# A change to a kernel

A Trainium2 kernel in raw Bass. Each change is traced through the code before it is run; then its result is given, and at the end why.

## The inputs

From the reference program:

~~~python
kernel_name = 'mk_seq_postln_d1_jaxref_r2_a62a91'
~~~

The reference program's inputs, by name, type and shape:

~~~text
L0_attn_x: float32 [4, 2048, 512]
L0_attn_fwd_log_real: float32 [128]
L0_attn_fwd_imag: float32 [128]
L0_attn_fwd_B_real: float32 [128, 512]
L0_attn_fwd_B_imag: float32 [128, 512]
L0_attn_fwd_C_real: float32 [512, 128]
L0_attn_fwd_C_imag: float32 [512, 128]
L0_attn_fwd_D: float32 [512]
L0_attn_fwd_log_Delta: float32 [128]
L0_attn_bwd_log_real: float32 [128]
L0_attn_bwd_imag: float32 [128]
L0_attn_bwd_B_real: float32 [128, 512]
L0_attn_bwd_B_imag: float32 [128, 512]
L0_attn_bwd_C_real: float32 [512, 128]
L0_attn_bwd_C_imag: float32 [512, 128]
L0_attn_bwd_D: float32 [512]
L0_attn_bwd_log_Delta: float32 [128]
L0_ffn_weight: float32 [512, 512]
~~~

## The kernel

This version passes the check below. Parts that the changes do not touch are left out, as marked.

~~~python
import concourse.bass as bass
from concourse import mybir
from collections import namedtuple
from contextlib import ExitStack
import numpy as np
P = 128
NB, L, H = 4, 2048, 512
T = 512
NK = L // T
HB = H // P
TB = T // P
EPS = 1e-5
LAM_MIN = 1e-6
MAGIC = 12582912.0
TWO_PI = 2 * np.pi
PI_1 = float(np.float32(6.28125))
PI_2 = float(np.float32(TWO_PI - PI_1))
PI_3 = float(np.float32(TWO_PI - PI_1 - PI_2))
PI_DOWN = float(np.nextafter(np.float32(np.pi), np.float32(0)))
F_, B_ = 0, 1
ORDER = (0, 3, 1, 2)
SCANS = (((0, 0), (1, 3), (0, 1), (0, 2)),
         ((1, 1), (0, 3), (1, 0), (0, 2)))
TAIL = ((NB - 1, 1, B_), (NB - 1, 3, F_), (NB - 1, 0, B_))
Half = namedtuple("Half", "visit scan")
def plan():
    halves = []
    for b in range(NB):
        for i in range(NK):
            for d in (F_, B_):
                back, c = SCANS[d][i]
                halves.append(Half((b, ORDER[i], d), (b - back, c, d) if b >= back else None))
    return halves + [Half(None, s) for s in TAIL]
HALVES = plan()
NV = 2 * NB * NK
SCANNED = [h.scan for h in HALVES if h.scan]
NUMBER = {s: n for n, s in enumerate(SCANNED)}
AT = {s: q for q, s in enumerate(h.scan for h in HALVES) if s}
def live(q):
    return HALVES[q].visit is not None and HALVES[q].visit == HALVES[q].scan
def opens(s):
    b, c, d = s
    return NUMBER[s] < NUMBER[(b, c, 1 - d)]
def chunks_by_end():
    out, at = [], 0
    for s in SCANNED:
        if not opens(s):
            at = max(at + 2, AT[s] + 3)
            out.append((s[0], s[1], at))
    return out
FEEDS = chunks_by_end()
PAIRS = {}
# ... lines 53 to 55 left out
END = max(PAIRS)
FEED_OF = {(b_, c_): f_ for f_, (b_, c_, _) in enumerate(FEEDS)}
def slots(spans, n):
    out, held = {}, [-1] * n
    before = {}
    who = [None] * n
    for key, begin, end in spans:
        i = min((k for k in range(n) if held[k] < begin), key=lambda k: held[k])
        out[key], before[key] = i, who[i]
        held[i], who[i] = end, key
    return out, before
V_SLOT, V_BEFORE = slots([(HALVES[q].visit, q, AT[HALVES[q].visit]) for q in range(NV) if not live(q)], 4)
NG = 5
G_SLOT, G_BEFORE = slots([((s[0], s[1]), AT[s] + 1, FEEDS[FEED_OF[(s[0], s[1])]][2])
                          for s in SCANNED if opens(s)], NG)
SECONDS = [s for s in SCANNED if not opens(s)]
SECOND = {s: k for k, s in enumerate(SECONDS)}
FIRST_B = min(n for n, s in enumerate(SCANNED) if s[2] == B_)
SECOND_OF = {s[0:2]: s for s in SECONDS}
W = 2 * P
LEAD = min(PAIRS)
TAIL_AT = NV - 1
ALONE = len(HALVES) + 1
Y_AT = {n: AT[s] + 1 for n, s in enumerate(SCANNED)}
Y_AT[0], Y_AT[2] = 3, 6
Y_OF = {q: n for n, q in Y_AT.items()}
def feed_set(q):
    if q <= TAIL_AT:
        return 2
    if q < ALONE:
        return 0 if (q - TAIL_AT) % 2 else 2
    return (1, 0, 2)[(q - ALONE) % 3]
STEP_OF = {p: q for q, p in PAIRS.items()}
SET_BEFORE = {}
for p_ in sorted(STEP_OF):
    SET_BEFORE[p_] = max((o for o in range(p_) if feed_set(STEP_OF[o]) == feed_set(STEP_OF[p_])), default=None)
def feed_bank(pf, pu, pair, k):
    i = feed_set(STEP_OF[pair])
    return pf[:, k, :] if i == 2 else pu[:, i, k, :]
def scan_banks(q):
    if q > TAIL_AT:
        return 1
    d = HALVES[q].scan[2]
    return 1 - d if beside(q) else d
def beside(q):
    return LEAD <= q <= TAIL_AT and not live(q)
def build(nc, x_d, bt_d, ct_d, wt_d, d_d, par_d, out_d):
    f32, f32r = mybir.dt.float32, mybir.dt.float32r
    ALU = mybir.AluOpType
    ACT = mybir.ActivationFunctionType
    ctx = ExitStack()
    with ctx:
        def sb(name, shape, dt=f32):
            return ctx.enter_context(nc.sbuf_tensor(name, [P] + shape, dt))
        def sem(name):
            return ctx.enter_context(nc.semaphore(name))
        x_a = sb("x_a", [HB, T])
        x_b = sb("x_b", [2, HB, T])
        x_hi = sb("x_hi", [HB, T], f32r)
        x_lo = sb("x_lo", [HB, T], f32r)
        bt_hi = sb("bt_hi", [HB, 4, P], f32r)
        bt_lo = sb("bt_lo", [HB, 4, P], f32r)
        ct_hi = sb("ct_hi", [4, H], f32r)
        ct_lo = sb("ct_lo", [4, H], f32r)
# ... lines 120 to 150 left out
        pu = ctx.enter_context(nc.psum_tensor("pu", [P, 2, 2, T], f32))
        py = ctx.enter_context(nc.psum_tensor("py", [P, 2, T], f32))
        pf = ctx.enter_context(nc.psum_tensor("pf", [P, 2, T], f32))
# ... lines 154 to 170 left out
        u_done = sem("u_done")
        in_products, rotated = sem("in_products"), sem("rotated")
        scanned, out_products = sem("scanned"), sem("out_products")
        st_ready, carried = sem("st_ready"), sem("carried")
        st_hi_ready, st_lo_ready = sem("st_hi_ready"), sem("st_lo_ready")
        seeded, y_done, gelu_ready, added = sem("seeded"), sem("y_done"), sem("gelu_ready"), sem("added")
# ... lines 177 to 184 left out
        phase = g[:, 0, :, :].rearrange("p (d c) t -> p d c t", d=2)
        bt_raw = g[:, 1, :, :].rearrange("p h (c q) -> p h c q", c=4)
        ct_raw = g[:, 2, :, :]
        wt_raw = g[:, 3, :, :]
# ... lines 189 to 193 left out
        log_re_delta, lambda_im = par[:, 0:4], par[:, 4:6]
        exps = sb("exps", [4])
        minus_re, delta = exps[:, 0:2], exps[:, 2:4]
        e_const = sb("e_const", [4])
        pairs = sb("pairs", [13, 2])
        (exponent, theta, turns, th_lo, lam_re, lam_im, is_small, keep, modulus, temp, lr, li,
         first_cos) = (pairs[:, i, :] for i in range(13))
        first_phase = sb("first_phase", [2, 2])
        first_sin = sb("first_sin", [2])
        gain = sb("gain", [3, 2])
        abs_sum, half_scale = sb("abs_sum", [1]), sb("half_scale", [1])
        minus_half_scale = sb("minus_half_scale", [1])
        def scan_of(q):
            return HALVES[q].scan if 0 <= q < len(HALVES) else None
        x_hi_2, x_lo_2 = (t[:, :, :, :].rearrange("p s h w -> p (s h w)").rearrange("p (h t) -> p h t", h=HB)
                          for t in (s_hi, s_lo))
        SECOND_HOME = (2, 4)
        def x_raw(i):
            return x_b[:, i, :, :] if i < 2 else x_a[:, :, :]
        def x_split(i):
            return (x_hi_2, x_lo_2) if i in SECOND_HOME else (x_hi[:, :, :], x_lo[:, :, :])
        def visit_before(i):
            return max((k for k in range(1, i) if (k in SECOND_HOME) == (i in SECOND_HOME)), default=None)
        def part(i, e):
            return 2 * (i - 1) + e + 1
        def splits(q):
            if q < LEAD:
                return {0: 2, 2: 3, 6: 4, 8: 5}.get(q)
            return (q + 1) // 2 if q % 2 and q + 1 < NV and (q + 1) // 2 > (LEAD - 1) // 2 + 1 else None
        block = ctx.enter_context(nc.Block())
        @block.sync
        def _(sp):
            def load_for_visit(i):
                b, k = divmod(i, NK)
                for e in range(2):
                    if i > 2:
                        sp.wait_ge(x_lo_ready, part(i - 1, e))
                    h = slice(2 * e, 2 * e + 2)
                    sp.dma_start(x_raw(i)[:, h, :], x_d[NK * b + ORDER[k], :, h, :])\
                      .then_inc(x_first[i][e] if i < 2 else xa_loaded[e], 16)
            def load_for_scan(n):
                b, c, _ = SCANNED[n]
                if n == 2:
                    sp.wait_ge(u_done, 2)
                if n == 3:
                    sp.wait_ge(x_lo_ready, part(1, 1))
                if n >= 2:
                    sp.wait_ge(seeded, HB * (n - 1))
                    if opens(SCANNED[n - 2]):
                        sp.wait_ge(added, 2 * (n - 1))
                sp.dma_start(x_b[:, n % 2, :, :], x_d[NK * b + c]).then_inc(xb_loaded[n % 2], 16)
            def store(pair):
                f, half = divmod(pair, 2)
                b, c, _ = FEEDS[f]
                for k in range(2):
                    t = 2 * half + k
                    if pair == PAIRS[END] and k == 1:
                        sp.wait_ge(last_ready, 1)
                    else:
                        sp.wait_ge(final_ready, 2 * pair + k + 1)
                    sp.dma_start(out_d[NK * b + c, P * t:P * t + P, :], res[:, t, :]).then_inc(stored[t], 16)
            sp.dma_start(par[:, :], par_d).then_inc(par_loaded, 16)
            sp.dma_start(bt_raw[:, :, 0:2, :], bt_d[:, :, 0:2, :]).then_inc(bt_loaded[F_], 16)
            load_for_visit(0)
            sp.dma_start(bt_raw[:, :, 2:4, :], bt_d[:, :, 2:4, :]).then_inc(bt_loaded[B_], 16)
            sp.dma_start(ct_raw, ct_d).then_inc(out_weights_loaded, 16)
            sp.dma_start(d_sb[:, :, :], d_d).then_inc(out_weights_loaded, 16)
            load_for_visit(1)
            sp.dma_start(wt_raw, wt_d).then_inc(wt_loaded, 16)
            load_for_visit(2)
            for q in range(END + 1):
                if scan_of(q) and q <= TAIL_AT and NUMBER[scan_of(q)] >= 2:
                    load_for_scan(NUMBER[scan_of(q)])
                if scan_of(q + 1) and q >= TAIL_AT:
                    load_for_scan(NUMBER[scan_of(q + 1)])
                if splits(q) and splits(q) + 1 < NB * NK:
                    load_for_visit(splits(q) + 1)
                if q in PAIRS:
                    store(PAIRS[q])
            for t in range(TB):
                sp.wait_ge(stored[t], 16 * len(FEEDS))
        @block.tensor
        def _(pe):
            def u_products(q, blocks):
                i, d = divmod(q, 2)
                hi, lo = x_split(i)
                if blocks[0] == 0:
                    if q >= 2:
                        pe.wait_ge(rotated, q - 1)
                        if scan_of(q - 2) and not beside(q - 2):
                            pe.wait_ge(st_ready, NUMBER[scan_of(q - 2)] + 1)
                        if beside(q - 1):
                            pe.wait_ge(st_ready, NUMBER[scan_of(q - 1)] + 1)
                    if i == 1:
                        pe.wait_ge(bt_hi_ready, d + 1)
                for h in blocks:
                    e = h // 2
                    if i == 0:
                        if h == 0:
                            pe.wait_ge(bt_loaded[d], 16)
                        if d == F_ and h % 2 == 0:
                            pe.wait_ge(x_first[0][e], 16)
                        for c in range(2):
                            mm = nc.tensor.matmul(pu[:, d, c, :], bt_raw[:, h, 2 * d + c, :], x_raw(0)[:, h, :],
                                                  start=(h == 0), stop=(h == HB - 1))
                        continue
                    if d == F_ and h % 2 == 0:
                        pe.wait_ge(x_hi_ready, part(i, e))
                    for c in range(2):
                        nc.tensor.matmul(pu[:, d, c, :], bt_hi[:, h, 2 * d + c, :], hi[:, h, :],
                                         start=(h == 0), stop=False)
                    if i == 1 and h == 0:
                        pe.wait_ge(bt_lo_ready, d + 1)
                    for c in range(2):
                        nc.tensor.matmul(pu[:, d, c, :], bt_lo[:, h, 2 * d + c, :], hi[:, h, :],
                                         start=False, stop=False)
                    if d == F_ and h % 2 == 0:
                        pe.wait_ge(x_lo_ready, part(i, e))
                    for c in range(2):
                        mm = nc.tensor.matmul(pu[:, d, c, :], bt_hi[:, h, 2 * d + c, :], lo[:, h, :],
                                              start=False, stop=(h == HB - 1))
                    if d == B_ and h == 1:
                        mm.then_inc(x_used, 1)
                if blocks[-1] == HB - 1:
                    mm.then_inc(u_done, 1)
            def y_products(n, e):
                d = SCANNED[n][2]
                if n == 0 and e == 0:
                    pe.wait_ge(ct_hi_ready, 1)
                    pe.wait_ge(ct_lo_ready, 1)
                if n == FIRST_B and e == 0:
                    pe.wait_ge(ct_hi_ready, 2)
                    pe.wait_ge(ct_lo_ready, 2)
                pe.wait_ge(st_hi_ready, n + 1)
                for k in range(2):
                    h = 2 * e + k
                    pe.wait_ge(seeded, HB * n + h + 1)
                    for c in range(2):
                        nc.tensor.matmul(py[:, k, :], ct_hi[:, 2 * d + c, P * h:P * h + P], st_hi[:, c, :],
                                         start=False, stop=False, skip_group_check=True)
                        nc.tensor.matmul(py[:, k, :], ct_lo[:, 2 * d + c, P * h:P * h + P], st_hi[:, c, :],
                                         start=False, stop=False, skip_group_check=True)
                pe.wait_ge(st_lo_ready, n + 1)
                for k in range(2):
                    h = 2 * e + k
                    for c in range(2):
                        mm = nc.tensor.matmul(py[:, k, :], ct_hi[:, 2 * d + c, P * h:P * h + P], st_lo[:, c, :],
                                              start=False, stop=(c == 1), skip_group_check=True)
                mm.then_inc(y_done, 1)
            def transposes(pair):
                pe.wait_ge(r_ready, pair + 1)
                if pair == 0:
                    pe.wait_ge(ident_ready, 2)
                    pe.wait_ge(wc_ready, HB)
                before = SET_BEFORE[pair]
                if before is not None:
                    pe.wait_ge(final_ready, 2 * before + 2)
                elif feed_set(STEP_OF[pair]) < 2:
                    last = max(q for q in range(STEP_OF[pair]) if scan_of(q)
                               and scan_banks(q) == feed_set(STEP_OF[pair]))
                    pe.wait_ge(st_ready, NUMBER[scan_of(last)] + 1)
                for k in range(2):
                    bank = feed_bank(pf, pu, pair, k)
                    for h in range(HB):
                        mm = nc.tensor.matmul(bank[:, P * h:P * h + P], r[:, h, P * k:P * k + P], ident[:, :],
                                              start=(h == 0), stop=False, is_transpose=True, skip_group_check=True)
                    mm.then_inc(t_done, 1)
            def feed_forward(pair, k):
                bank = feed_bank(pf, pu, pair, k)
                if k == 0:
                    pe.wait_ge(s_hi_ready, pair + 1)
                if pair > PAIRS[TAIL_AT]:
                    pe.wait_ge(r_stats, 2 * (pair - PAIRS[TAIL_AT]) - 1 + k)
                else:
                    pe.wait_ge(summed_up, 2 * pair + k + 1)
                for h in range(HB):
                    nc.tensor.matmul(bank, s_hi[:, pair % 2, h, P * k:P * k + P], wc[:, h, :],
                                     start=False, stop=False, skip_group_check=True)
                if k == 0:
                    pe.wait_ge(s_lo_ready, pair + 1)
                for h in range(HB):
                    mm = nc.tensor.matmul(bank, s_lo[:, pair % 2, h, P * k:P * k + P], wc[:, h, :],
                                          start=False, stop=(h == HB - 1), skip_group_check=True)
                mm.then_inc(ff_done, 1)
            def warm_up():
                pe.wait_ge(over_h_ready, 1)
                for _ in range(20):
                    nc.tensor.matmul(pf[:, 1, 0:P], over_h[:, :], over_h[:, :], start=True, stop=True)
            def prime():
                pe.wait_ge(bt_hi_ready, 1)
                for k in range(2):
                    nc.tensor.matmul(py[:, k, :], bt_hi[:, 0, 0, :], bt_hi[:, 0:2, 0:2, :], start=True, stop=True)\
                      .then_inc(primed, 1)
            def mean_setup():
                pe.wait_ge(abs_sums, 1)
                pe.wait_ge(over_h_ready, 1)
                nc.tensor.matmul(pf[:, 0, 0:1], over_h[:, :], abs_sum[:, :], start=True, stop=True)\
                  .then_inc(mean_abs, 1)
            def row_means_setup():
                pe.wait_ge(ternary_ready, 1)
                for h in range(HB):
                    mm = nc.tensor.matmul(pf[:, 1, :], over_h[:, :], ternary[:, h, :],
                                          start=(h == 0), stop=(h == HB - 1))
                mm.then_inc(row_means, 1)
            first, second, whole = range(0, 2), range(2, HB), range(HB)
            warm_up()
            u_products(0, whole)
            for q in range(LEAD):
                n = Y_OF.get(q)
                if n is None:
                    u_products(q + 1, whole)
                else:
                    u_products(q + 1, first)
                    y_products(n, 0)
                    u_products(q + 1, second)
                    y_products(n, 1)
                if q == 0:
                    prime()
                if q == 1:
                    mean_setup()
                if q == 6:
                    row_means_setup()
            for q in range(LEAD, TAIL_AT):
                transposes(PAIRS[q])
                y_products(Y_OF[q], 0)
                feed_forward(PAIRS[q], 0)
                feed_forward(PAIRS[q], 1)
                y_products(Y_OF[q], 1)
                u_products(q + 1, whole)
            transposes(PAIRS[TAIL_AT])
            for q in range(TAIL_AT, ALONE):
                y_products(Y_OF[q], 0)
                feed_forward(PAIRS[q], 0)
# ... lines 427 to 435 left out
        def _(act):
            def weights_high(d):
                act.wait_ge(bt_loaded[d], 16)
                c = slice(2 * d, 2 * d + 2)
                nc.scalar.activation(bt_hi[:, :, c, :], bt_raw[:, :, c, :], ACT.Copy).then_inc(bt_hi_ready, 1)
            def first_turn():
                act.wait_ge(theta_ready, 1)
                nc.scalar.activation(first_sin[:, :], first_phase[:, 0, :], ACT.Sin)
                nc.scalar.activation(first_cos, first_phase[:, 1, :], ACT.Sin, scale=-1.0).then_inc(first_sincos, 1)
            def tables(d):
                act.wait_ge(phase_ready, d + 1)
                nc.scalar.activation(tab[:, d, 1, :], phase[:, d, 0, :], ACT.Sin)
                nc.scalar.activation(tab[:, d, 0, :], phase[:, d, 1, :], ACT.Sin, scale=-1.0).then_inc(sincos_ready, 1)
            def out_weights_parts(d):
                act.wait_ge(out_weights_loaded, 32)
                act.wait_ge(gain_ready, 1)
                part = ct_part[d]
                for i, (c, f) in enumerate(((0, 0), (0, 1), (1, 1), (1, 2))):
                    op = nc.scalar.activation(part[:, i, :], ct_raw[:, 2 * d + c, :], ACT.Identity,
                                              scale=gain[:, f, d:d + 1])
                op.then_inc(ct_scaled, 1)
            def out_weights_high(d):
                act.wait_ge(ct_turned, d + 1)
                c = slice(2 * d, 2 * d + 2)
                nc.scalar.activation(ct_hi[:, c, :], ct_raw[:, c, :], ACT.Copy).then_inc(ct_hi_ready, 1)
            def abs_setup():
                act.wait_ge(wt_loaded, 16)
                act.wait_ge(sincos_ready, 2)
                nc.scalar.activation(g[:, 0, :, :], wt_raw, ACT.Abs, accum_out=abs_sum[:, :]).then_inc(abs_sums, 1)
            def x_high(i, e):
                if i < 2:
                    act.wait_ge(x_first[i][e], 16)
                else:
                    act.wait_ge(xa_loaded[e], 16 * (i - 1))
                last = visit_before(i)
                if last is not None and e == 0:
                    act.wait_ge(x_used, last)
                elif last is not None:
                    act.wait_ge(u_done, 2 * last + 2)
                h = slice(2 * e, 2 * e + 2)
                nc.scalar.activation(x_split(i)[0][:, h, :], x_raw(i)[:, h, :], ACT.Copy).then_inc(x_hi_ready, 1)
            def states_high(n):
                if n:
                    act.wait_ge(y_done, 2 * n)
                act.wait_ge(st_ready, n + 1)
                nc.scalar.activation(st_hi[:, :, :], st[:, :, :], ACT.Copy).then_inc(st_hi_ready, 1)
                b, _, d = SCANNED[n]
                edge = T - 1 if d == F_ else 0
                nc.scalar.activation(carry[:, d, b % 2, :], st[:, :, edge], ACT.Copy).then_inc(carried, 1)
            def seeds(n, e):
                d = SCANNED[n][2]
                if n < 2:
                    act.wait_ge(x_first[n][0], 16)
                    act.wait_ge(x_first[n][1], 16)
                else:
                    act.wait_ge(xb_loaded[n % 2], 16 * (n // 2))
                if n == 0 and e == 0:
                    act.wait_ge(primed, 2)
                    act.wait_ge(out_weights_loaded, 32)
                else:
                    act.wait_ge(gelu_ready, 2 * n + e)
                for k in range(2):
                    h = 2 * e + k
                    nc.scalar.activation(py[:, k, :], x_b[:, n % 2, h, :], ACT.Identity,
                                         scale=d_sb[:, d, h:h + 1]).then_inc(seeded, 1)
            def gelu(n, e):
                s = SCANNED[n]
                key = s[0:2]
                if opens(s):
                    before = G_BEFORE[key]
                    if e == 0 and before is not None:
                        act.wait_ge(s_lo_ready, 2 * FEED_OF[before] + 2)
                        act.wait_ge(r_ready, 2 * FEED_OF[before] + 2)
                    elif e == 0 and G_SLOT[key] >= 3:
                        act.wait_ge(ternary_ready, 1)
                    dst = g[:, G_SLOT[key], 2 * e:2 * e + 2, :]
                else:
                    if SECOND[s]:
                        act.wait_ge(added, 2 * NUMBER[SECONDS[SECOND[s] - 1]] + e + 1)
                    dst = g2[:, e, :, :]
                act.wait_ge(y_done, 2 * n + e + 1)
                nc.scalar.activation(dst, py[:, :, :], ACT.Gelu).then_inc(gelu_ready, 1)
            def summed(pair):
                f, e = divmod(pair, 2)
                key = FEEDS[f][0:2]
                act.wait_ge(added, 2 * NUMBER[SECOND_OF[key]] + 2)
                return g[:, G_SLOT[key], :, W * e:W * e + W]
            def scaled(pair):
                if pair == 0:
                    act.wait_ge(scale_ready, 1)
                else:
                    act.wait_ge(t_done, 2 * pair)
                nc.scalar.activation(r[:, :, :], summed(pair), ACT.Identity, scale=inv_scale[:, 0:1]).then_inc(r_ready, 1)
            def high(pair):
                if pair >= 2:
                    act.wait_ge(ff_done, 2 * (pair - 1))
                else:
                    act.wait_ge(u_done, 2 * SECOND_HOME[-1] + 2)
                nc.scalar.activation(s_hi[:, pair % 2, :, :], summed(pair), ACT.Copy).then_inc(s_hi_ready, 1)
            def sums(pair):
# ... lines 536 to 539 left out
                for k in range(2):
                    tile = 2 * pair + k
                    act.wait_ge(t_done, tile + 1)
                    nc.scalar.activation(square[:, k, :], feed_bank(pf, pu, pair, k), ACT.Square,
                                         accum_out=square_sum[:, k:k + 1]).then_inc(squared, 1)
                    nc.scalar.activation(copied[:, k, :], feed_bank(pf, pu, pair, k), ACT.Copy,
                                         accum_out=plain_sum[:, pair % 2, k:k + 1]).then_inc(summed_up, 1)
                act.wait_ge(squared, 2 * pair + 2)
# ... lines 548 to 550 left out
            def final(pair):
                act.wait_ge(shift_ready, pair + 1)
                for k in range(1 if pair == PAIRS[END] else 2):
                    tile = 2 * pair + k
                    if tile >= TB:
                        act.wait_ge(stored[tile % TB], 16 * (tile // TB))
                    nc.scalar.activation(res[:, tile % TB, :], feed_bank(pf, pu, pair, k), ACT.Identity,
                                         bias=shift[:, k:k + 1], scale=rstd[:, k:k + 1]).then_inc(final_ready, 1)
            first_turn()
            weights_high(F_)
            weights_high(B_)
            tables(F_)
            tables(B_)
            x_high(1, 0)
            x_high(1, 1)
            out_weights_parts(F_)
            out_weights_parts(B_)
            abs_setup()
            out_weights_high(F_)
            for q in range(LEAD):
                n = Y_OF.get(q)
                if n is not None:
                    gelu(n, 0)
                    seeds(n, 1)
                if splits(q):
                    x_high(splits(q), 0)
                    x_high(splits(q), 1)
                if scan_of(q):
                    states_high(NUMBER[scan_of(q)])
                if n is not None:
                    gelu(n, 1)
                if q == 0:
                    seeds(0, 0)
                elif q + 1 in Y_OF and Y_OF[q + 1]:
                    seeds(Y_OF[q + 1], 0)
                if q == 1:
                    out_weights_high(B_)
            scaled(PAIRS[LEAD])
            high(PAIRS[LEAD])
            for q in range(LEAD, TAIL_AT + 1):
                n = Y_OF[q]
                if splits(q):
                    x_high(splits(q), 0)
                sums(PAIRS[q])
                gelu(n, 0)
                seeds(n, 1)
                if splits(q):
                    x_high(splits(q), 1)
                scaled(PAIRS[q + 1])
                high(PAIRS[q + 1])
                states_high(n + 1)
                gelu(n, 1)
                seeds(n + 1, 0)
                final(PAIRS[q])
            for q in range(TAIL_AT + 1, ALONE):
# ... lines 606 to 612 left out
                gelu(n, 1)
                if scan_of(q):
                    seeds(n + 1, 0)
                    states_high(n + 1)
            scaled(PAIRS[ALONE + 1])
            for q in range(ALONE, END + 1):
# ... lines 619 to 625 left out
        def _(pool):
            count = [0]
            def link(ins):
                count[0] += 1
                ins.then_inc(pool_step, 1)
                pool.wait_ge(pool_step, count[0])
# ... lines 632 to 636 left out
            def tt(out, a, b_, op):
                link(nc.gpsimd.tensor_tensor(out, a, b_, op))
            def ts(out, a, s1, s2, op1, op2=None):
                link(nc.gpsimd.tensor_scalar(out, a, s1, s2, op1, op2) if op2 else
                     nc.gpsimd.tensor_scalar(out, a, s1, s2, op1))
            def constants_setup():
                nc.gpsimd.memset(ident[:, :], 0.0).then_inc(ident_ready, 1)
                pool.wait_ge(ident_ready, 1)
                nc.gpsimd.affine_select(out=ident[:, :], in_=ident[:, :], compare_op=ALU.not_equal, fill=1.0,
                                        base=0, pattern=[[-1, P]], channel_multiplier=1).then_inc(ident_ready, 1)
# ... lines 647 to 660 left out
            def decay_setup():
                pool.wait_ge(exponent_ready, 1)
                nc.gpsimd.tensor_tensor(rho[:, :], e_const[:, 0:2], exponent, ALU.pow).then_inc(decay_ready, 1)
# ... lines 664 to 680 left out
            def weights_low(d):
                pool.wait_ge(bt_hi_ready, d + 1)
                c = slice(2 * d, 2 * d + 2)
                nc.gpsimd.tensor_tensor(bt_lo[:, :, c, :], bt_raw[:, :, c, :], bt_hi[:, :, c, :].bitcast(f32),
                                        ALU.subtract).then_inc(bt_lo_ready, 1)
            def out_weights_low(d):
                pool.wait_ge(ct_hi_ready, d + 1)
                c = slice(2 * d, 2 * d + 2)
                nc.gpsimd.tensor_tensor(ct_lo[:, c, :], ct_raw[:, c, :], ct_hi[:, c, :].bitcast(f32),
                                        ALU.subtract).then_inc(ct_lo_ready, 1)
            def x_low(i, e):
                pool.wait_ge(x_hi_ready, part(i, e))
                h = slice(2 * e, 2 * e + 2)
                hi, lo = x_split(i)
                nc.gpsimd.tensor_tensor(lo[:, h, :], x_raw(i)[:, h, :], hi[:, h, :].bitcast(f32),
                                        ALU.subtract).then_inc(x_lo_ready, 1)
            def out_weights_turn(d):
                pool.wait_ge(ct_scaled, d + 1)
                nc.gpsimd.tensor_tensor(ct_raw[:, 2 * d:2 * d + 2, :], ct_part[d][:, 0:2, :], ct_part[d][:, 2:4, :],
                                        ALU.add).then_inc(ct_turned, 1)
            def states_low(n):
                pool.wait_ge(st_hi_ready, n + 1)
                nc.gpsimd.tensor_tensor(st_lo[:, :, :], st[:, :, :], st_hi[:, :, :].bitcast(f32),
                                        ALU.subtract).then_inc(st_lo_ready, 1)
            def norm_factors(pair):
                pool.wait_ge(var_ready, pair + 1)
                if pair:
                    pool.wait_ge(final_ready, 2 * pair)
                nc.gpsimd.tensor_tensor(rstd[:, :], var[:, :], minus_half[:, :], ALU.pow).then_inc(rstd_ready, 1)
                pool.wait_ge(rstd_ready, pair + 1)
                nc.gpsimd.tensor_tensor(shift[:, :], neg_mean[:, :], rstd[:, :], ALU.mult).then_inc(shift_ready, 1)
            def sum_low(pair):
                f, e = divmod(pair, 2)
                pool.wait_ge(s_hi_ready, pair + 1)
                nc.gpsimd.tensor_tensor(s_lo[:, pair % 2, :, :], g[:, G_SLOT[FEEDS[f][0:2]], :, W * e:W * e + W],
                                        s_hi[:, pair % 2, :, :].bitcast(f32), ALU.subtract).then_inc(s_lo_ready, 1)
            def add(n, e):
                s = SCANNED[n]
                h = slice(2 * e, 2 * e + 2)
                total = g[:, G_SLOT[s[0:2]], h, :]
                pool.wait_ge(gelu_ready, 2 * n + e + 1)
                if opens(s):
                    other = x_b[:, n % 2, h, :]
                else:
                    pool.wait_ge(added, 2 * NUMBER[(s[0], s[1], 1 - s[2])] + e + 1)
                    other = g2[:, e, :, :]
                nc.gpsimd.tensor_tensor(total, total, other, ALU.add).then_inc(added, 1)
            decay_setup()
            modulus_setup()
            gain_setup()
            pool.wait_ge(phase_ready, 2)
            weights_low(F_)
            weights_low(B_)
            x_low(1, 0)
            x_low(1, 1)
            out_weights_turn(F_)
            constants_setup()
            out_weights_turn(B_)
            for q in range(LEAD):
                n = Y_OF.get(q)
                if n is not None:
                    add(n, 0)
                if splits(q):
                    x_low(splits(q), 0)
                    x_low(splits(q), 1)
                if scan_of(q):
                    states_low(NUMBER[scan_of(q)])
                if n is not None:
                    add(n, 1)
                if q == 0:
                    out_weights_low(F_)
                if q == 1:
                    out_weights_low(B_)
            sum_low(PAIRS[LEAD])
            for q in range(LEAD, ALONE):
                n = Y_OF[q]
                if splits(q):
                    x_low(splits(q), 0)
                add(n, 0)
                if splits(q):
                    x_low(splits(q), 1)
                sum_low(PAIRS[q + 1])
                if q <= TAIL_AT:
                    norm_factors(PAIRS[q])
                if scan_of(q):
                    states_low(n + 1)
                if q > TAIL_AT:
                    norm_factors(PAIRS[q])
# ... lines 769 to 774 left out
        def _(dve):
            count = [0]
            def link(ins):
                count[0] += 1
                ins.then_inc(setup_step, 1)
                dve.wait_ge(setup_step, count[0])
            V = nc.vector
            def tables_setup():
# ... lines 783 to 803 left out
                link(V.tensor_tensor(th_lo, theta, th_hi[:, :].bitcast(f32), ALU.subtract))
                for d in (F_, B_):
                    ph, q = phase[:, d, 0, :], phase[:, d, 1, :]
                    link(V.tensor_scalar(ph, jv[:, d, :], th_hi[:, d:d + 1].bitcast(f32), None, ALU.mult))
# ... lines 808 to 811 left out
                    link(V.scalar_tensor_tensor(out=ph, in0=jv[:, d, :], scalar=th_lo[:, d:d + 1], in1=ph,
                                                op0=ALU.mult, op1=ALU.add))
                    link(V.tensor_scalar(ph, ph, PI_DOWN, -PI_DOWN, ALU.min, ALU.max))
                    link(V.scalar_tensor_tensor(out=q, in0=ph, scalar=-1.0, in1=ph, op0=ALU.mult, op1=ALU.max))
                    V.tensor_scalar(q, q, float(np.pi / 2), None, ALU.subtract).then_inc(phase_ready, 1)
                    if d == F_:
                        dve.wait_ge(modulus_ready, 1)
                        V.reciprocal(modulus, modulus).then_inc(inverse_ready, 1)
            def thresholds_setup():
                dve.wait_ge(mean_abs, 1)
                link(V.tensor_scalar(scale[:, :], pf[:, 0, 0:1], 1.0 / H, EPS, ALU.mult, ALU.max))
                link(V.tensor_scalar(half_scale[:, :], scale[:, :], 0.5, None, ALU.mult))
                link(V.tensor_scalar(minus_half_scale[:, :], scale[:, :], -0.5, None, ALU.mult))
                link(V.reciprocal(inv_scale[:, :], scale[:, :]))
                V.tensor_scalar(eps_2[:, :], inv_scale[:, :], inv_scale[:, 0:1], EPS * EPS, ALU.mult, ALU.mult)\
                 .then_inc(scale_ready, 1)
            def ternary_setup():
                link(V.tensor_scalar(below, wt_raw, minus_half_scale[:, :], None, ALU.is_lt))
                V.scalar_tensor_tensor(out=ternary, in0=wt_raw, scalar=half_scale[:, 0:1], in1=below,
                                       op0=ALU.is_gt, op1=ALU.subtract).then_inc(ternary_ready, 1)
            def centre_setup():
                dve.wait_ge(row_means, 1)
                for h in range(HB):
                    V.tensor_tensor(wc[:, h, :], ternary[:, h, :], pf[:, 1, :], ALU.subtract).then_inc(wc_ready, 1)
            def wide(d, c):
                return tab[:, d, c:c + 1, :].to_broadcast([P, 2, T])
            def rotate_in(q):
                visit = HALVES[q].visit
                d = visit[2]
                u = pu[:, d, :, :]
                if q < 2:
                    dve.wait_ge(sincos_ready, q + 1)
                if q:
                    dve.wait_ge(rotated, q)
                    o = q if beside(q) else q - 1
                    if scan_of(o):
                        dve.wait_ge(st_ready, NUMBER[scan_of(o)] + 1)
                dve.wait_ge(u_done, q + 1)
                V.tensor_tensor(prod[:, :, :], u, wide(d, 0), ALU.mult)
                V.tensor_tensor(u, u, wide(d, 1), ALU.mult).then_inc(in_products, 1)
                dve.wait_ge(in_products, q + 1)
                if live(q):
                    re, im = u[:, 1, :], u[:, 0, :]
                else:
                    re, im = (v[:, V_SLOT[visit], c, :] for c in range(2))
                V.tensor_tensor(re, prod[:, 0, :], u[:, 1, :], ALU.add)
                V.tensor_tensor(im, prod[:, 1, :], u[:, 0, :], ALU.subtract).then_inc(rotated, 1)
            def scan(q):
                b, c, d = s = HALVES[q].scan
                dve.wait_ge(rotated, q if beside(q) else min(q + 1, NV))
                if NUMBER[s]:
                    dve.wait_ge(st_ready, NUMBER[s])
                begins = c == (0 if d == F_ else NK - 1)
                if not begins:
                    before = (b, c - 1, F_) if d == F_ else (b, c + 1, B_)
                    dve.wait_ge(carried, NUMBER[before] + 1)
                if q == 0:
                    dve.wait_ge(decay_ready, 1)
                for k in range(2):
                    z = pu[:, scan_banks(q), 1 - k, :]
                    xs = z if live(q) else v[:, V_SLOT[s], k, :]
                    if d == B_:
                        z, xs = z[:, ::-1], xs[:, ::-1]
                    init = 0.0 if begins else carry[:, d, b % 2, k:k + 1]
                    op = V.tensor_tensor_scan(z, rho[:, d:d + 1].to_broadcast([P, T]), xs, init, ALU.mult, ALU.add)
                op.then_inc(scanned, 1)
            def turn_out(q):
                n = NUMBER[HALVES[q].scan]
                d = HALVES[q].scan[2]
                u = pu[:, scan_banks(q), :, :]
                dve.wait_ge(scanned, n + 1)
                V.tensor_tensor(prod[:, :, :], u, wide(d, 0), ALU.mult)
                V.tensor_tensor(u, u, wide(d, 1), ALU.mult).then_inc(out_products, 1)
            def states_out(q):
                n = NUMBER[HALVES[q].scan]
                u = pu[:, scan_banks(q), :, :]
                dve.wait_ge(out_products, n + 1)
                if n:
                    dve.wait_ge(st_lo_ready, n)
                    dve.wait_ge(carried, n)
                V.tensor_tensor(st[:, 0, :], prod[:, 1, :], u[:, 0, :], ALU.subtract)
                V.tensor_tensor(st[:, 1, :], prod[:, 0, :], u[:, 1, :], ALU.add).then_inc(st_ready, 1)
            def rotate_out(q):
                turn_out(q)
                states_out(q)
            def result_stats(pair):
                for k in range(2):
                    tile = 2 * pair + k
                    dve.wait_ge(ff_done, tile + 1)
                    V.bn_stats(stats[:, k, :], feed_bank(pf, pu, pair, k)).then_inc(w_stats, 1)
                for k in range(2):
                    dve.wait_ge(w_stats, 2 * pair + k + 1)
# ... lines 904 to 916 left out
            def sum_stats(pair):
                late = pair - PAIRS[TAIL_AT] - 1
                for k in range(2):
                    dve.wait_ge(t_done, 2 * pair + k + 1)
                    V.bn_stats(stats_r[:, k, :], feed_bank(pf, pu, pair, k)).then_inc(r_stats, 1)
                for k in range(2):
                    dve.wait_ge(r_stats, 2 * late + k + 1)
                    op = V.bn_aggr(mv_r[:, k, :], stats_r[:, k, :])
                op.then_inc(r_moments, 1)
                dve.wait_ge(r_moments, late + 1)
                V.tensor_scalar(r_var[:, pair % 2, :], mv_r[:, :, 1], EPS, eps_2[:, 0:1], ALU.mult, ALU.add)\
                 .then_inc(r_term, 1)
            def tile_stats(pair, k):
                dve.wait_ge(ff_done, 2 * pair + k + 1)
                V.bn_stats(stats[:, k, :], feed_bank(pf, pu, pair, k)).then_inc(w_stats, 1)
            def variance(pair):
                for k in range(2):
                    dve.wait_ge(w_stats, 2 * pair + k + 1)
                    op = V.bn_aggr(mv[:, k, :], stats[:, k, :])
                op.then_inc(w_moments, 1)
                dve.wait_ge(w_moments, pair + 1)
                dve.wait_ge(r_term, pair - PAIRS[TAIL_AT])
                dve.wait_ge(shift_ready, pair)
                V.tensor_scalar(neg_mean[:, :], mv[:, :, 0], -1.0, None, ALU.mult)
                V.tensor_scalar(var[:, 0:1], mv[:, 0, 1:2], r_var[:, pair % 2, 0:1], None, ALU.add)
                V.tensor_scalar(var[:, 1:2], mv[:, 1, 1:2], r_var[:, pair % 2, 1:2], None, ALU.add)\
                 .then_inc(var_ready, 1)
            def final(pair, k):
                tile = 2 * pair + k
                dve.wait_ge(shift_ready, pair + 1)
                dve.wait_ge(stored[tile % TB], 16 * (tile // TB))
                V.tensor_scalar(res[:, tile % TB, :], feed_bank(pf, pu, pair, k), rstd[:, k:k + 1], shift[:, k:k + 1],
                                ALU.mult, ALU.add).then_inc(last_ready, 1)
            tables_setup()
            for q in range(LEAD):
                rotate_in(q)
                if scan_of(q):
                    scan(q)
                    rotate_out(q)
                if q == 2:
                    thresholds_setup()
                if q == 5:
                    ternary_setup()
                if q == 8:
                    centre_setup()
            for q in range(LEAD, TAIL_AT + 1):
                if live(q):
                    rotate_in(q)
                    scan(q)
                    rotate_out(q)
                else:
                    scan(q)
                    rotate_out(q)
                    rotate_in(q)
                result_stats(PAIRS[q])
            for q in range(TAIL_AT + 1, ALONE):
                sum_stats(PAIRS[q])
                if scan_of(q):
                    scan(q)
                    turn_out(q)
                tile_stats(PAIRS[q], 0)
                if scan_of(q):
                    states_out(q)
                tile_stats(PAIRS[q], 1)
# ... lines 981 to 989 left out
def kernel(**inputs):
# ... lines 991 to 1007 left out
    args = [nc.dram_tensor(f"{n}_dram", v.shape, _mybir.dt.from_np(v.dtype), kind="ExternalInput").ap()
            for n, v in arrays.items()]
    out = nc.dram_tensor("out_dram", (NB * NK, T, H), _mybir.dt.float32, kind="ExternalOutput").ap()
# ... lines 1011 to 1014 left out
~~~

## The check

Each version is built for the chip and then run in the instruction-level simulator with its race detector on. The run must end, and the outputs must be finite and agree with the reference within bounds. A version can fail by a data race, a semaphore race, a deadlock, NaN or inf, wrong values, a read of memory that it has not written, or a refusal by the build. The simulator fills memory that was never written with NaN and refuses most reads of bytes that still belong to an earlier tile.

## Change 1, to the kernel above

~~~diff
--- before.py
+++ after.py
@@ -77,7 +77,8 @@
 TAIL_AT = NV - 1
 ALONE = len(HALVES) + 1
 Y_AT = {n: AT[s] + 1 for n, s in enumerate(SCANNED)}
-Y_AT[0], Y_AT[2] = 3, 6
+Y_AT[0], Y_AT[1], Y_AT[2] = 4, 5, 6
+SPLIT_OF = {Y_AT[n] - 1 if n else 0: n for n in Y_AT}
 Y_OF = {q: n for n, q in Y_AT.items()}
 def feed_set(q):
     if q <= TAIL_AT:
@@ -95,8 +96,14 @@
 def scan_banks(q):
     if q > TAIL_AT:
         return 1
+    if live(q):
+        return in_banks(q)
     d = HALVES[q].scan[2]
     return 1 - d if beside(q) else d
+def in_banks(q):
+    return {2: 2, 3: 0, 4: 1, 5: 2}.get(q, q % 2)
+def in_banks_before(q):
+    return max((o for o in range(q) if in_banks(o) == in_banks(q)), default=None)
 def beside(q):
     return LEAD <= q <= TAIL_AT and not live(q)
 def build(nc, x_d, bt_d, ct_d, wt_d, d_d, par_d, out_d):
@@ -203,6 +210,8 @@
         gain = sb("gain", [3, 2])
         abs_sum, half_scale = sb("abs_sum", [1]), sb("half_scale", [1])
         minus_half_scale = sb("minus_half_scale", [1])
+        def banks(i):
+            return pf[:, :, :] if i == 2 else pu[:, i, :, :]
         def scan_of(q):
             return HALVES[q].scan if 0 <= q < len(HALVES) else None
         x_hi_2, x_lo_2 = (t[:, :, :, :].rearrange("p s h w -> p (s h w)").rearrange("p (h t) -> p h t", h=HB)
@@ -218,7 +227,7 @@
             return 2 * (i - 1) + e + 1
         def splits(q):
             if q < LEAD:
-                return {0: 2, 2: 3, 6: 4, 8: 5}.get(q)
+                return {2: 3, 6: 4, 8: 5}.get(q)
             return (q + 1) // 2 if q % 2 and q + 1 < NV and (q + 1) // 2 > (LEAD - 1) // 2 + 1 else None
         block = ctx.enter_context(nc.Block())
         @block.sync
@@ -261,6 +270,7 @@
             load_for_visit(1)
             sp.dma_start(wt_raw, wt_d).then_inc(wt_loaded, 16)
             load_for_visit(2)
+            load_for_visit(3)
             for q in range(END + 1):
                 if scan_of(q) and q <= TAIL_AT and NUMBER[scan_of(q)] >= 2:
                     load_for_scan(NUMBER[scan_of(q)])
@@ -277,11 +287,13 @@
             def u_products(q, blocks):
                 i, d = divmod(q, 2)
                 hi, lo = x_split(i)
+                out = banks(in_banks(q))
                 if blocks[0] == 0:
-                    if q >= 2:
-                        pe.wait_ge(rotated, q - 1)
-                        if scan_of(q - 2) and not beside(q - 2):
-                            pe.wait_ge(st_ready, NUMBER[scan_of(q - 2)] + 1)
+                    o = in_banks_before(q)
+                    if o is not None:
+                        pe.wait_ge(rotated, o + 1)
+                        if scan_of(o) and not beside(o):
+                            pe.wait_ge(st_ready, NUMBER[scan_of(o)] + 1)
                         if beside(q - 1):
                             pe.wait_ge(st_ready, NUMBER[scan_of(q - 1)] + 1)
                     if i == 1:
@@ -294,23 +306,23 @@
                         if d == F_ and h % 2 == 0:
                             pe.wait_ge(x_first[0][e], 16)
                         for c in range(2):
-                            mm = nc.tensor.matmul(pu[:, d, c, :], bt_raw[:, h, 2 * d + c, :], x_raw(0)[:, h, :],
+                            mm = nc.tensor.matmul(out[:, c, :], bt_raw[:, h, 2 * d + c, :], x_raw(0)[:, h, :],
                                                   start=(h == 0), stop=(h == HB - 1))
                         continue
                     if d == F_ and h % 2 == 0:
                         pe.wait_ge(x_hi_ready, part(i, e))
                     for c in range(2):
-                        nc.tensor.matmul(pu[:, d, c, :], bt_hi[:, h, 2 * d + c, :], hi[:, h, :],
+                        nc.tensor.matmul(out[:, c, :], bt_hi[:, h, 2 * d + c, :], hi[:, h, :],
                                          start=(h == 0), stop=False)
                     if i == 1 and h == 0:
                         pe.wait_ge(bt_lo_ready, d + 1)
                     for c in range(2):
-                        nc.tensor.matmul(pu[:, d, c, :], bt_lo[:, h, 2 * d + c, :], hi[:, h, :],
+                        nc.tensor.matmul(out[:, c, :], bt_lo[:, h, 2 * d + c, :], hi[:, h, :],
                                          start=False, stop=False)
                     if d == F_ and h % 2 == 0:
                         pe.wait_ge(x_lo_ready, part(i, e))
                     for c in range(2):
-                        mm = nc.tensor.matmul(pu[:, d, c, :], bt_hi[:, h, 2 * d + c, :], lo[:, h, :],
+                        mm = nc.tensor.matmul(out[:, c, :], bt_hi[:, h, 2 * d + c, :], lo[:, h, :],
                                               start=False, stop=(h == HB - 1))
                     if d == B_ and h == 1:
                         mm.then_inc(x_used, 1)
@@ -387,6 +399,7 @@
             def mean_setup():
                 pe.wait_ge(abs_sums, 1)
                 pe.wait_ge(over_h_ready, 1)
+                pe.wait_ge(rotated, 6)
                 nc.tensor.matmul(pf[:, 0, 0:1], over_h[:, :], abs_sum[:, :], start=True, stop=True)\
                   .then_inc(mean_abs, 1)
             def row_means_setup():
@@ -409,9 +422,9 @@
                     y_products(n, 1)
                 if q == 0:
                     prime()
-                if q == 1:
+                if q == 5:
                     mean_setup()
-                if q == 6:
+                if q == 7:
                     row_means_setup()
             for q in range(LEAD, TAIL_AT):
                 transposes(PAIRS[q])
@@ -564,9 +577,10 @@
             x_high(1, 0)
             x_high(1, 1)
             out_weights_parts(F_)
+            x_high(2, 0)
+            x_high(2, 1)
             out_weights_parts(B_)
             abs_setup()
-            out_weights_high(F_)
             for q in range(LEAD):
                 n = Y_OF.get(q)
                 if n is not None:
@@ -575,15 +589,16 @@
                 if splits(q):
                     x_high(splits(q), 0)
                     x_high(splits(q), 1)
-                if scan_of(q):
-                    states_high(NUMBER[scan_of(q)])
+                if q in SPLIT_OF:
+                    states_high(SPLIT_OF[q])
                 if n is not None:
                     gelu(n, 1)
                 if q == 0:
                     seeds(0, 0)
+                    out_weights_high(F_)
                 elif q + 1 in Y_OF and Y_OF[q + 1]:
                     seeds(Y_OF[q + 1], 0)
-                if q == 1:
+                if q == 2:
                     out_weights_high(B_)
             scaled(PAIRS[LEAD])
             high(PAIRS[LEAD])
@@ -733,9 +748,9 @@
             weights_low(B_)
             x_low(1, 0)
             x_low(1, 1)
+            x_low(2, 0)
+            x_low(2, 1)
             out_weights_turn(F_)
-            constants_setup()
-            out_weights_turn(B_)
             for q in range(LEAD):
                 n = Y_OF.get(q)
                 if n is not None:
@@ -743,14 +758,16 @@
                 if splits(q):
                     x_low(splits(q), 0)
                     x_low(splits(q), 1)
-                if scan_of(q):
-                    states_low(NUMBER[scan_of(q)])
+                if q in SPLIT_OF:
+                    states_low(SPLIT_OF[q])
                 if n is not None:
                     add(n, 1)
                 if q == 0:
                     out_weights_low(F_)
-                if q == 1:
+                    out_weights_turn(B_)
+                if q == 2:
                     out_weights_low(B_)
+                    constants_setup()
             sum_low(PAIRS[LEAD])
             for q in range(LEAD, ALONE):
                 n = Y_OF[q]
@@ -838,7 +855,7 @@
             def rotate_in(q):
                 visit = HALVES[q].visit
                 d = visit[2]
-                u = pu[:, d, :, :]
+                u = banks(in_banks(q))
                 if q < 2:
                     dve.wait_ge(sincos_ready, q + 1)
                 if q:
@@ -868,7 +885,7 @@
                 if q == 0:
                     dve.wait_ge(decay_ready, 1)
                 for k in range(2):
-                    z = pu[:, scan_banks(q), 1 - k, :]
+                    z = banks(scan_banks(q))[:, 1 - k, :]
                     xs = z if live(q) else v[:, V_SLOT[s], k, :]
                     if d == B_:
                         z, xs = z[:, ::-1], xs[:, ::-1]
@@ -878,13 +895,13 @@
             def turn_out(q):
                 n = NUMBER[HALVES[q].scan]
                 d = HALVES[q].scan[2]
-                u = pu[:, scan_banks(q), :, :]
+                u = banks(scan_banks(q))
                 dve.wait_ge(scanned, n + 1)
                 V.tensor_tensor(prod[:, :, :], u, wide(d, 0), ALU.mult)
                 V.tensor_tensor(u, u, wide(d, 1), ALU.mult).then_inc(out_products, 1)
             def states_out(q):
                 n = NUMBER[HALVES[q].scan]
-                u = pu[:, scan_banks(q), :, :]
+                u = banks(scan_banks(q))
                 dve.wait_ge(out_products, n + 1)
                 if n:
                     dve.wait_ge(st_lo_ready, n)
@@ -953,9 +970,8 @@
                 if scan_of(q):
                     scan(q)
                     rotate_out(q)
-                if q == 2:
+                if q == 6:
                     thresholds_setup()
-                if q == 5:
                     ternary_setup()
                 if q == 8:
                     centre_setup()
~~~

### Trace

1. Hunks in diff order:
 - `Y_AT` moves scan 0's output from step 3 to 4, pins 1 at 5, and adds `SPLIT_OF`.
 - `scan_banks`, `in_banks`, `in_banks_before` and `banks` bring `pf` in as input set 2.
 - `splits` loses `0: 2`. Sync gains `load_for_visit(3)` before its loop.
 - `u_products` writes `banks(in_banks(q))` and waits by `in_banks_before`.
 - `mean_setup` gains `rotated` 6 and moves to q=5. `row_means_setup` moves to q=7.
 - ACT: `x_high(2)` is hoisted, `out_weights_high` moves, `states_high` follows `SPLIT_OF`.
 - Pool: `x_low(2)` is hoisted; `out_weights_turn(B)`, `constants_setup` and `states_low` move.
 - DVE: the PSUM views change, and thresholds and ternary move to q=6.

2. Schedule by hand. Scans: n0 q0, n1 q3, n2 q4, n3 q6, n4 q7, n5 q8, n6 q9. q0, 3, 4, 6, 7 and 8 are live; q9 is not. The `PAIRS` body is not printed; the first feed `at` is 7+3=10 and the other constants fit LEAD=10. `Y_OF` becomes 4:0, 5:1, 6:2, 7:3, 8:4, 9:5, 10:6. `SPLIT_OF` gives 0:0, 4:1, 5:2, 6:3, 7:4, 8:5, 9:6. Each of n0 to n6 is split once before LEAD, and the later loop starts with `states_high(7)`. No number is lost.

3. Banks. `in_banks` for q0..9 is 0,1,2,0,1,2,0,1,0,1. Predecessors: q3→0, q4→1, q5→2, q6→3, q7→4, q8→6, q9→7, then q-2. Does each overwrite wait for its readers? u(3) waits `rotated` 1 and `st_ready` 1. u(4) waits `rotated` 2, and q1 has no scan. u(5) waits `rotated` 3. u(6) waits 4 and `st_ready` 2. u(7) waits 5 and `st_ready` 3. u(8) waits 7 and `st_ready` 4. Live scans use the same set through `scan_banks`; q9 returns d=1, its input set. All overwrites are covered.

4. Does u(2), now without a wait, collide in `pf`? Only `warm_up` touched `pf` before, on the same TensorE, and the Trainium skill's TensorE page says MATMULs start and complete in program order. u(2) opens each bank with `start=(h == 0)`, which overwrites.

5. Could `mean_setup` hit `pf` while DVE reads it? q5 is the last input in set 2. `pe.wait_ge(rotated, 6)` covers `rotate_in(5)`. `row_means_setup` follows on PE and writes bank k=1 only, while thresholds reads k=0. Pair 0's transposes wait `wc_ready` HB, which follows both DVE readers. Closed.

6. `prod` and DVE order: `rotate_in(1)` waits `st_ready` 1; q2 and q3 follow through `rotated`. `rotate_in(5)` waits `st_ready` 3. Input moves do not remove these waits.

7. Input loads. Visit 2 is loaded with no wait. `x_high(2,e)` waits `xa_loaded` 16, and `visit_before(2)` is None. The new `load_for_visit(3)` waits `x_lo_ready` 3 and 4, from the hoisted `x_low(2)`. That pool call needs only `x_hi_ready` 3 and 4, from ACT setup, which needs no PE result. Sync cannot stick. At q=2 visit 4 waits 5 and 6; `x_high(3)` waits `xa_loaded` 32. One transfer per semaphore is in flight, so no count is met by a mixture.

8. `x_high(3,0)` at ACT q=2 overwrites visit 1's `x_hi`. It waits `x_used` 1, from u(3) h=1; the other half waits `u_done` 4. `x_high(4)` waits `x_used` 2 and `u_done` 6, after u(5). Both hold.

9. Output weights. Pool turns F before its loop. ACT q=0 runs `states_high(0)`, `seeds(0, 0)`, then `out_weights_high(F_)` with `ct_turned` 1. `primed` comes after u(1), which has no ACT dependency beyond setup. Pool q=0 does low(F), then turn(B). ACT q=2 waits `ct_turned` 2 for high(B), and pool q=2 does low(B). y(0) waits 1 and y(1) waits 2. `gelu(2)` overwrites `ct_raw` in slot 2 after y(1) passed those waits. No cycle.

10. Could hoisted `x_high(2)` overwrite scratch in `s_hi`/`s_lo`? The definitions of `ct_part`, `jv` and `below` are left out. `jv` is safe wherever it lies: `tables(B_)` waits `phase_ready` 2 first. An alias with `ct_part` cannot be decided from printed lines.

11. Does delaying y(0) deadlock the state chain? DVE q3 `states_out` needs `st_lo_ready` 1 and `carried` 1, given by the n0 split at q=0. DVE q4 needs 2, from ACT `states_high(1)` at q=4, which waits `y_done` 2. ACT has already issued `gelu(0, 0)` and `seeds(0, 1)`. PE q4 needs `rotated` 3 for u(5), then `st_hi_ready` 1 and `seeded` 4. DVE q2 supplies `rotated` 3. It runs.

12. Middle trip q=5. ACT q4 ends with `seeds(1, 0)`, so y(1,0) finds `seeded` 6. ACT q5: `gelu(1,0)`, `seeds(1,1)`, `states_high(2)` after `y_done` 4, then `seeds(2,0)`. The last needs `load_for_scan(2)`, which waits `seeded` 4 and `added` 2, supplied by pool q4. PE's wait for `rotated` 6 needs DVE past n2, which needs only `st_lo_ready` 2. Closed.

13. q=6 and 7. DVE finishes n3 with `st_lo_ready` 3 from pool q5, then takes `mean_abs` from PE q5. ACT q7 `gelu(3, 0)` waits `ternary_ready`, already reachable. Scan load 3 waits `added` 4, and visit 5's load waits `x_lo_ready` 7 and 8 from pool q6; neither needs later sync work. PE q7 `row_means` needs ternary from DVE q6, and DVE q8 takes `row_means` after u(8), issued before it. y(3,1) needs `seeds(3,1)`, after that gelu. No loop.

14. Last early trips and neighbours. q9 rotates set 1 into `v`, then scans into set 1 as non-live; u(10) waits `rotated` 9 and `st_ready` 6. `states_high` for n6 at q=9 matches PE q10. The printed `constants_setup` only makes `ident`, first needed by pair 0, so moving it cannot starve `warm_up` of `over_h`. `carry`: scan n2 needs `carried` 1, n3 needs 3 (ACT q5), n4 needs 2. All are met.

15. Weighing. No printed line shows a fault. The riskiest new access is u(5) and `mean_setup` writing `pf` behind DVE, closed by `rotated` 3 and `pe.wait_ge(rotated, 6)`. What remains is the unseen placement of `ct_part`. The forecast is a pass.

Verdict before the run: it passes the check (chance of passing: 78 in 100).

### Result

The version passed the check. It also gave the right result on a Trainium2 chip.

## Why change 1 passed

A near version deadlocked:

~~~text
DeadlockException: Deadlock detected!
simulate(): machine quiescent with 41 timeline(s) still parked — deadlock:
  core 0 I-3268: parked on SemWait { wait: SyncWait { sync_type: semaphore, id: 152, ant_name: Some("y_done"), wait_mode: sem_ge_imm, wait_value: Some(2), wait_reg: None }, receive_overhead_ns: 4 }
  core 0 I-4577: parked on SemWait { wait: SyncWait { sync_type: semaphore, id: 149, ant_name: Some("st_hi_ready"), wait_mode: sem_ge_imm, wait_value: Some(2), wait_reg: None }, receive_overhead_ns: 35 }
[cut]
~~~

From that version to this one:

~~~diff
--- before.py
+++ after.py
@@ -79,4 +79,5 @@
 Y_AT = {n: AT[s] + 1 for n, s in enumerate(SCANNED)}
 Y_AT[0], Y_AT[1], Y_AT[2] = 4, 5, 6
+SPLIT_OF = {Y_AT[n] - 1 if n else 0: n for n in Y_AT}
 Y_OF = {q: n for n, q in Y_AT.items()}
 def feed_set(q):
@@ -589,6 +590,6 @@
                     x_high(splits(q), 0)
                     x_high(splits(q), 1)
-                if scan_of(q):
-                    states_high(NUMBER[scan_of(q)])
+                if q in SPLIT_OF:
+                    states_high(SPLIT_OF[q])
                 if n is not None:
                     gelu(n, 1)
@@ -758,6 +759,6 @@
                     x_low(splits(q), 0)
                     x_low(splits(q), 1)
-                if scan_of(q):
-                    states_low(NUMBER[scan_of(q)])
+                if q in SPLIT_OF:
+                    states_low(SPLIT_OF[q])
                 if n is not None:
                     add(n, 1)
~~~

The riskiest place is the split of scan 1, now that scan 0's output has moved to step 4. ACT's `states_high(1)` runs `act.wait_ge(y_done, 2 * n)`, which is `y_done` 2. The second increment comes from `y_products(0, 1)`, which needs `seeded` 3 and 4. Those come from `seeds(0, 1)` in ACT's own step 4.

The near version called `states_high` wherever `scan_of(q)` holds, so scan 1 was split at q=3. ACT parked there before it could issue `seeds(0, 1)`. PE could then reach only `y_done` 1. The message fits: I-3268 waits for `y_done` 2 (likely ACT in `states_high(1)`), and I-4577 waits for `st_hi_ready` 2 (likely Pool in `states_low(1)`). The other parked lines are cut.

`SPLIT_OF = {Y_AT[n] - 1 if n else 0: n for n in Y_AT}` gives 0:0, 4:1, 5:2, 6:3. `states_high(1)` therefore follows `seeds(0, 1)` in step 4, and `states_low(1)` moves with it. DVE's `states_out(4)` gets `st_lo_ready` 2 and `carried` 2.

The deciding rule comes from the code: an in-order engine must not wait for a count that depends on its own later instruction. The given result also reports a correct run on the chip.

The trace in hindsight. Step 11 decided it: `states_high(1)` waits for `y_done` 2 only after ACT "has already issued `gelu(0, 0)` and `seeds(0, 1)`". Steps 2 and 12 support it with the split map and the next trip. Step 12 says that DVE needs "only" `st_lo_ready` 2 for n2, but `states_out(4)` also waits for `carried` 2, which the same `states_high(1)` call supplies.

Step 15 ranks the `pf` reuse as the riskiest access, while the near version shows the split order failing; step 11 had closed that place. In step 2, LEAD=10 is inferred, because the `PAIRS` lines are left out. Step 14 clears the move of `constants_setup` from its printed lines alone; the place where `over_h` is made is not shown. Step 10 leaves the placement of `ct_part` open, and names `below` without closing it. The pass shows no harmful overlap detected in the simulated run; the placement itself remains unprinted.

To carry over. When an output stage is moved later in a hand-ordered pipeline, check each wait on its completion count against the same engine's later instructions that feed that stage. Recheck which step splits the next state.
